# Mamba-style scan layer with grouped top-8 routed and shared experts

A Trainium2 kernel in raw Bass, and a series of changes to it. Each change is traced through the code, then its result is given.

`route_stage` and `scan_stage` normalise rows, choose experts and run the sequence scan; `plan_stage` then lists 128-row tiles with their expert and flags such as `fresh`, and `expert_stage` walks that list. For each new expert, six weight chunks pass through the three-slot ring `stage`; the scalar engine copies each to `w_hi[q]`, the vector engine writes the remainder to `w_lo[q]`, and `split_hi` and `split_lo` count those steps, `split_lo` starting at `NST - 1`. The tensor engine transposes gathered rows, forms gate, up and down products from the hi and lo parts, and the vector engine scales the result into `y[q]`. The Pool engine scatters the routing lists, gathers rows two tiles ahead into `xraw[q]`, and accumulates `y[q]` into `out` one DMA at a time under the semaphore `added`. Each engine runs its own stream, and semaphores alone order one engine against another.

## The inputs

The reference program's inputs, by name, type and shape:

~~~text
L0_attn_feat_patch: float32 [2, 4096, 1024]
L0_attn_ln_w: float32 [1024]
L0_attn_ln_b: float32 [1024]
L0_attn_in_proj_W: float32 [96, 1024]
L0_attn_conv_w: float32 [96, 1, 3]
L0_attn_conv_b: float32 [96]
L0_attn_x_proj_W: float32 [38, 96]
L0_attn_dt_proj_W: float32 [96, 6]
L0_attn_dt_proj_b: float32 [96]
L0_attn_A_log: float32 [96, 16]
L0_attn_D_param: float32 [96]
L0_attn_out_proj_W: float32 [1024, 96]
L0_ffn_router_w: float32 [1024, 32]
L0_ffn_router_bias: float32 [32]
L0_ffn_w_gate: float32 [32, 1024, 512]
L0_ffn_w_up: float32 [32, 1024, 512]
L0_ffn_w_down: float32 [32, 512, 1024]
L0_ffn_sw_gate: float32 [1024, 1024]
L0_ffn_sw_up: float32 [1024, 1024]
L0_ffn_sw_down: float32 [1024, 1024]
~~~

## The kernel

This version passes the check below. Parts that the changes do not touch are left out, as marked.

~~~python
import concourse.bass as bass
from concourse import mybir
from contextlib import ExitStack
F32 = mybir.dt.float32
F32R = mybir.dt.float32r
BF16 = mybir.dt.bfloat16
I32 = mybir.dt.int32
U32 = mybir.dt.uint32
ALU = mybir.AluOpType
ACT = mybir.ActivationFunctionType
AX = mybir.AxisListType
P = 128
H = 1024
KH = H // P
E, G, TKG, K = 32, 8, 4, 8
EG = E // G
I = 512
KI = I // P
SH = 2
D, N, R = 96, 16, 6
PG = P // N
NG = D // PG
C = 512
J = C // P
EPS = 1e-5
ROUTED_SCALE = 2.5
NCH = 6
NST = 3
WC = 2048
PLAN = 5 * P
PLAN_STEPS = 23
def wait_apart(eng, passed, sem, value):
    eng.wait_ge(sem, value)
    eng.sem_inc(passed, 1)
class Steps:
    def __init__(self, eng, sem, base=0, passed=None):
        self.eng, self.sem, self.base, self.passed, self.n = eng, sem, base, passed, 0
    def __call__(self, ins, apart=False):
        self.n += 1
        ins.then_inc(self.sem, 1)
        if apart:
            wait_apart(self.eng, self.passed, self.sem, self.base + self.n)
        else:
            self.eng.wait_ge(self.sem, self.base + self.n)
def bc(ap, axis, shape):
    return ap.unsqueeze(axis).to_broadcast(shape)
def route_stage(nc, T, B, io):
    (x, xn_d, base_d, out, table, rw, ipw, lnw, lnb, rbias, zT, cnt_base, slots, payload) = io
    NC = T // C
    CPB = NC // B
    FILL = 512
    FILLS = 16 * (E * T // (P * FILL) + SH + 3)
    with ExitStack() as ctx:
        def sb(name, shape, dt=F32):
            return ctx.enter_context(nc.sbuf_tensor(name, shape, dt))
        def ring(name, shape, dt=F32):
            return [sb(f"{name}{i}", shape, dt) for i in range(2)]
        def pb(name, shape, dt=F32):
            return ctx.enter_context(nc.psum_tensor(name, shape, dt))
        def sem(name):
            return ctx.enter_context(nc.semaphore(name))
# ... lines 62 to 123 left out
        const_loaded = sem("const_loaded")
        dve_passed = sem("dve_passed")
        iotas = sem("iotas")
        fills = sem("fills")
# ... lines 128 to 156 left out
        def _(sp):
            def rows(dram, c):
                return dram[bass.ds(c * C, C)].rearrange("(j p) h -> p j h", p=P)
            def load(c, i):
                sp.dma_start(xt[i][:], rows(x, c)).then_inc(x_loaded[i], 16)
            def store(c, i, n):
                sp.wait_ge(xn_ready, n * J)
                sp.dma_start(rows(xn_d, c), xn[i][:]).then_inc(xn_stored[i], 16)
                sp.wait_ge(base_ready, n)
                sp.dma_start(rows(base_d, c), bs[:]).then_inc(base_stored, 16)
# ... lines 167 to 175 left out
            for c in range(E * T // span):
                sp.dma_start(table[c * span:(c + 1) * span].rearrange("(p f) w -> p f w", p=P),
                             fill[:]).then_inc(fills, 16)
            sp.dma_start(table[(E + SH) * T:(E + SH) * T + C], fill[0:1]).then_inc(fills, 16)
            for s in range(SH):
                sp.dma_start(table[(E + s) * T:(E + s + 1) * T].rearrange("(p f) w -> p f w", p=P),
                             shared_fill[:]).then_inc(fills, 16)
# ... lines 183 to 236 left out
            def evacuate(c, n):
                for j in range(J):
                    for h in range(2):
                        act.wait_ge(tp_ready, c * (2 * J) + 2 * j + h + 1)
                        nc.scalar.activation(xnT[j % 2][:, h * 4:h * 4 + 4], tp[h][:], ACT.Copy)\
                            .then_inc(tp_free, 1)
            def choose(c, i):
                act.wait_ge(lg_ready, c * J + J)
                nc.scalar.activation(score[i][:], lg[i][:, :, 0:E], ACT.Sigmoid).then_inc(score_ready, 1)
            def border(c):
                at = (c + 1) * (C + 2)
                act.wait_ge(zp_ready, c + 1)
                nc.scalar.activation(zT[0:D, bass.ds(at + 1, C)], zp[0:D], ACT.Copy)
                nc.scalar.activation(zT[0:D, bass.ds(at - 1, 1)], zp[0:D, 0:1], ACT.Copy)
                nc.scalar.activation(zT[0:D, bass.ds(at + C + 2, 1)], zp[0:D, C - 1:C], ACT.Copy)\
                    .then_inc(zp_free, 1)
# ... lines 253 to 275 left out
            def transposes(c, j, i):
                pe.wait_ge(xn_ready, c * J + j + 1)
                for h in range(2):
                    pe.wait_ge(tp_free, c * (2 * J) + 2 * j + h + 1)
                    for k in range(4):
                        last = nc.tensor.transpose(tp[h][:, k], xn[i][:, j, (h * 4 + k) * P:(h * 4 + k + 1) * P],
                                                   ident[:])
                    last.then_inc(tp_ready, 1)
            def project(c, j, i):
                pe.wait_ge(tp_free, c * (2 * J) + 2 * j + 4)
                if j == 0:
                    pe.wait_ge(lg_free, c + 1)
                for k in range(KH):
                    last = nc.tensor.matmul(lg[i][:, j], xnT[j % 2][:, k], wcat[:, k], start=k == 0,
                                            stop=k == KH - 1)
                last.then_inc(lg_ready, 1)
            def forward(c, i):
                transposes(c, 0, i)
                for j in range(J):
                    project(c, j, i)
                    if j + 1 < J:
                        transposes(c, j + 1, i)
            def rest(c):
                pe.wait_ge(z_ready, c + 1)
                pe.wait_ge(zp_free, c + 1)
                for j in range(J):
                    last = nc.tensor.transpose(zp[0:D, j * P:(j + 1) * P], z[:, j], ident[:])
                last.then_inc(zp_ready, 1)
                pe.wait_ge(sel_ready, c + 1)
                pe.wait_ge(rank_free, c + 1)
                for j in range(J):
                    for jj in range(j):
                        nc.tensor.matmul(rank[:, j * E:(j + 1) * E], ones_b[:], sel[:, jj], start=jj == 0,
                                         stop=False)
                    nc.tensor.matmul(rank[:, j * E:(j + 1) * E], tri[:], sel[:, j], start=j == 0, stop=True)
                for j in range(J):
                    last = nc.tensor.matmul(rank[:, J * E:J * E + E], ones_b[:], sel[:, j], start=j == 0,
                                            stop=j == J - 1)
                last.then_inc(rank_ready, 1)
# ... lines 315 to 323 left out
        def _(dve):
# ... lines 325 to 342 left out
            LN = 4
            RT = 25
            def norms(c, i, loads, stored):
                s = Steps(dve, ln_step, c * LN, dve_passed)
                dve.wait_ge(x_loaded[i], loads)
                for j in range(J):
# ... lines 349 to 372 left out
            def route(c, i):
                s = Steps(dve, rt_step, c * RT, dve_passed)
                dve.wait_ge(score_ready, c + 1)
                dve.wait_ge(rstd2_ready, c + 1)
# ... lines 377 to 464 left out
def scan_stage(nc, T, B, io):
    (base_d, out, zT, convw, convb, xpT, xpB, xpC, dtT, dtb, alog, dpar, opT) = io
    NC = T // C
    CPB = NC // B
    with ExitStack() as ctx:
        def sb(name, shape, dt=F32):
            return ctx.enter_context(nc.sbuf_tensor(name, shape, dt))
        def ring(name, shape, dt=F32):
            return [sb(f"{name}{i}", shape, dt) for i in range(2)]
        def pb(name, shape, dt=F32):
            return ctx.enter_context(nc.psum_tensor(name, shape, dt))
        def sem(name):
            return ctx.enter_context(nc.semaphore(name))
# ... lines 478 to 521 left out
        loaded = sem("loaded")
        dve_passed = sem("dve_passed")
        sp_passed = sem("sp_passed")
        consts = sem("consts")
# ... lines 526 to 541 left out
        y_acc = sem("y_acc")
        y_ready = sem("y_ready")
        op_ready = sem("op_ready")
        op_free = sem("op_free")
# ... lines 546 to 551 left out
        def _(sp):
            for dst, src in ((cw, convw), (cb, convb), (w_dt, xpT), (w_B, xpB), (w_C, xpC), (w_dtp, dtT),
                             (b_dt, dtb), (a_log, alog), (dp, dpar), (w_o, opT)):
                sp.dma_start(dst[:], src).then_inc(loaded, 16)
            with sp.Fori(0, NC) as c:
                for j in range(J):
                    sp.dma_start(bs[j][:], base_d[bass.ds(c * C + j * P, P)]).then_inc(base_in[j], 16)
                for j in range(J):
                    sp.wait_ge(op_free, c * (2 * J) + 2 * j + 4)
                    sp.dma_start(out[bass.ds(c * C + j * P, P)], bs[j][:]).then_inc(base_out, 16)
                wait_apart(sp, sp_passed, base_out, c * (16 * J) + 16 * J)
# ... lines 563 to 587 left out
        def _(act):
            a = nc.scalar
            def silu(n, r):
                act.wait_ge(conv_ready, n + 1)
                act.wait_ge(y_ready, n + 1)
                a.activation(u[r][:], conv[:], ACT.Silu, bias=cb[:]).then_inc(u_ready, 1)
            def projected(n, r):
                act.wait_ge(proj_ready, n * 2 + 1)
                a.activation(dr[:], proj[0:R], ACT.Copy)
                a.activation(Bs[r][:], op[0][:], ACT.Copy)
                a.activation(Cs[r][:], op[1][:], ACT.Copy).then_inc(bc_ready, 1)
            def logs(n):
                act.wait_ge(pre_ready, n + 1)
                a.activation(ab[:], pre[:], ACT.Abs).then_inc(act_sp, 1)
                act.wait_ge(act_sp, n * 3 + 1)
                a.activation(ex[:], ab[:], ACT.Exp, scale=-1.0).then_inc(act_sp, 1)
                act.wait_ge(act_sp, n * 3 + 2)
                a.activation(ln[:], ex[:], ACT.Ln, bias=1.0).then_inc(act_sp, 1)
            def highs(n, r):
                act.wait_ge(delta_ready, n + 1)
                a.activation(d_hi[r][:], delta[:], ACT.Copy)
                a.activation(du_hi[r][:], du[:], ACT.Copy).then_inc(hi_ready, 1)
# ... lines 610 to 633 left out
        def _(pe):
# ... lines 635 to 638 left out
            def project(n, r):
                pe.wait_ge(u_ready, n + 1)
                pe.wait_ge(op_free, (n - 2) * (2 * J) + 2 if not isinstance(n, int) or n > 1 else 2)
                m(proj[0:R], w_dt[:], u[r][:], start=True, stop=True)
                m(op[0][:], w_B[:], u[r][:], start=True, stop=True)
                m(op[1][:], w_C[:], u[r][:], start=True, stop=True).then_inc(proj_ready, 1)
            def time_step(n):
                pe.wait_ge(bc_ready, n + 1)
                m(proj[0:D], w_dtp[:], dr[:], start=True, stop=True).then_inc(proj_ready, 1)
            def spread_to(c, r, q):
                n = c * NG + q
                pe.wait_ge(dA_ready, n + 1)
                pe.wait_ge(dBu_ready, n + 1)
                m(rep_d[q % 2][:], spread[:, q], d_hi[r][:], start=True, stop=False)
                m(rep_d[q % 2][:], spread[:, q], d_lo[r][:], start=False, stop=True)
                m(rep_u[q % 2][:], spread[:, q], du_hi[r][:], start=True, stop=False)
                m(rep_u[q % 2][:], spread[:, q], du_lo[r][:], start=False, stop=True).then_inc(rep_ready, 1)
            def out_half(c, n):
                j, h = n // 2, n % 2
                if n == 0:
                    pe.wait_ge(y_ready, c + 3)
                pe.wait_ge(op_free, c * (2 * J) + n + 1)
                m(op[h][:], yT[:, j * P:(j + 1) * P], w_o[:, h * 512:(h + 1) * 512], start=True,
                  stop=True).then_inc(op_ready, 1)
            def body(c, r, first=False):
                for q in range(NG):
                    if q + 2 < NG:
                        spread_to(c, r, q + 2)
                    else:
                        if q + 2 == NG:
                            pe.wait_ge(parts_ready, c + 2)
                        spread_to(c + 1, 1 - r, q + 2 - NG)
                    pe.wait_ge(hc_ready, c * NG + q + 3)
                    if q == 0 and not first:
                        pe.wait_ge(y_ready, c + 2)
                    m(yp[0:D], gather[:, q], hc[q % 2][:], start=q == 0, stop=q == NG - 1).then_inc(y_acc, 1)
                    if q == 1:
# ... lines 676 to 693 left out
        def _(dve):
# ... lines 695 to 703 left out
            dve.sem_inc(dA_free, 2)
            dve.sem_inc(y_ready, 2)
            ST = 11
            def convolve(n, wait=True):
                s = Steps(dve, dve_step, n * ST)
                at = (n + 1) * (C + 2)
                if wait:
                    dve.wait_ge(u_ready, n)
                s(v.tensor_scalar(conv[:], zT[0:D, bass.ds(at, C)], cw[:, 0:1], None, ALU.mult))
                s(v.scalar_tensor_tensor(out=conv[:], in0=zT[0:D, bass.ds(at + 1, C)], scalar=cw[:, 1:2],
                                         in1=conv[:], op0=ALU.mult, op1=ALU.add))
                v.scalar_tensor_tensor(out=conv[:], in0=zT[0:D, bass.ds(at + 2, C)], scalar=cw[:, 2:3],
                                       in1=conv[:], op0=ALU.mult, op1=ALU.add).then_inc(conv_ready, 1)
            def bias_dt(n):
                dve.wait_ge(proj_ready, n * 2 + 2)
                v.tensor_scalar(pre[:], proj[0:D], b_dt[:], None, ALU.add).then_inc(pre_ready, 1)
# ... lines 720 to 740 left out
            def lows(n, r):
                dve.wait_ge(hi_ready, n + 1)
                v.tensor_tensor(d_lo[r][:], delta[:], d_hi[r][:], ALU.subtract)
                v.tensor_tensor(du_lo[r][:], du[:], du_hi[r][:], ALU.subtract).then_inc(parts_ready, 1)
            def tail(c, r):
                dve.wait_ge(y_acc, c * NG + NG + 2)
                v.scalar_tensor_tensor(out=yT[:], in0=u[r][:], scalar=dp[:], in1=yp[0:D], op0=ALU.mult,
                                       op1=ALU.add).then_inc(y_ready, 1)
            def add_half(c, n):
                j, h = n // 2, n % 2
                if h == 0:
                    dve.wait_ge(base_in[j], c * 16 + 16)
                dve.wait_ge(op_ready, c * (2 * J) + n + 1)
                v.tensor_tensor(bs[j][:, h * 512:(h + 1) * 512], op[h][:],
                                bs[j][:, h * 512:(h + 1) * 512], ALU.add).then_inc(op_free, 1)
# ... lines 756 to 769 left out
                    if q == 0 and not first:
                        tail(c - 1, 1 - r)
                    if 4 <= q < 4 + 2 * J and not first:
                        add_half(c - 1, q - 4)
                    if q == 4:
                        bias_dt(c + 1)
                    if 5 <= q < 9:
                        softplus(c + 1, 1 - r, q - 5)
                    if q == 9:
                        convolve(c + 2)
            v.memset(state[:], 0.0).then_inc(state_set, 1)
            convolve(0, False)
            bias_dt(0)
            dve.wait_ge(bc_ready, 1)
            for part in range(4):
                softplus(0, 0, part)
            lows(0, 0)
            convolve(1)
            dve.wait_ge(state_set, 1)
            body(0, 0, True)
            body(1, 1)
            with dve.Fori(1, CPB // 2) as i:
                for r in range(2):
                    body(i * 2 + r, r)
            with dve.Fori(1, B) as b:
                dve.wait_ge(dA_free, b * (CPB * NG) + 2)
                v.memset(state[:], 0.0).then_inc(state_set, 1)
                wait_apart(dve, dve_passed, state_set, b + 1)
                with dve.Fori(0, CPB // 2) as i:
                    for r in range(2):
                        body(b * CPB + i * 2 + r, r)
            tail(NC - 1, 1)
            for n in range(2 * J):
                add_half(NC - 1, n)
def wait_past(eng, sem, value, passed=None):
    if not isinstance(value, int) or value > 0:
        if passed:
            wait_apart(eng, passed, sem, value)
        else:
            eng.wait_ge(sem, value)
def plan_stage(nc, T, cnt_base, plan, ahead, xn_d, table, plan_d, w_all):
    starts, experts, fresh, runs, kinds = plan
    NSH = SH * T // P
    NF = plan_d.shape[1] // P
    PAD = (E + SH) * T
    with ExitStack() as ctx:
        def sb(name, shape, dt=F32):
            return ctx.enter_context(nc.sbuf_tensor(name, shape, dt))
        reg_i = sb("reg_i", [P, E], I32)
        blk_i = sb("blk_i", [P, NF], I32)
        reg_f = sb("reg_f", [P, E])
        blk = sb("blk", [P, NF])
        cnt = sb("cnt", [P, E])
        cnt_int = sb("cnt_int", [P, E], I32)
        nblk = sb("nblk", [P, E])
        some = sb("some", [P, E])
        one = sb("one", [P, E])
        cum = sb("cum", [P, E])
        before = sb("before", [P, NF, E])
        part = sb("part", [P, NF, E])
        eid = sb("eid", [P, NF])
        first = sb("first", [P, NF])
        start = sb("start", [P, NF])
        idle = sb("idle", [P, NF])
        live = sb("live", [P, NF])
        rows_i = [sb(f"row{n}", [P, NF], I32) for n in range(5)]
        made = ctx.enter_context(nc.semaphore("made"))
        done = ctx.enter_context(nc.semaphore("done"))
        listed = ctx.enter_context(nc.semaphore("listed"))
        block = ctx.enter_context(nc.Block())
        @block.sync
        def _(sp):
            for q in range(NST):
                sp.dma_start(ahead["stage"][q][:], w_all[E * NCH + q]).then_inc(ahead["staged"][q], 16)
            for t in range(2):
                sp.dma_start(ahead["idx_g"][t][:], table[E * T + t * P:E * T + (t + 1) * P])\
                    .then_inc(ahead["idx_loaded"][t], 16)
            sp.wait_ge(done, PLAN_STEPS)
            for n in range(5):
# ... lines 849 to 854 left out
        def _(pool):
# ... lines 856 to 859 left out
            for t in range(2):
                pool.wait_ge(ahead["idx_loaded"][t], 16)
                g.indirect_dma_start(out=ahead["xraw"][t][:], out_offset=None, in_=xn_d,
                                     in_offset=bass.IndirectOffsetOnAxis(ap=ahead["idx_g"][t][:, 0:1], axis=0))\
# ... lines 864 to 867 left out
            g.iota(starts[:, 0:NSH], pattern=[[P, NSH]], base=E * T, channel_multiplier=0)
            g.iota(experts[:, 0:NSH].rearrange("p (a b) -> p a b", a=SH), pattern=[[1, SH], [0, T // P]],
                   base=E, channel_multiplier=0).then_inc(made, 1)
        @block.vector
        def _(dve):
# ... lines 873 to 875 left out
            v.memset(kinds[:, 0:NSH], 2)
            v.memset(fresh[:, 0:NSH], 0)
            v.memset(runs[:, 0:T // P], 0)
            s(v.memset(runs[:, T // P:NSH], 1))
            for n in range(SH):
                last = v.memset(fresh[:, n * (T // P):n * (T // P) + 1], 1)
            s(last)
            dve.wait_ge(made, 1)
# ... lines 884 to 897 left out
            s(v.tensor_reduce(start[:], part[:], AX.X, ALU.add))
            v.tensor_scalar(rows_i[3][:], start[:], float(SH), None, ALU.add)
            v.tensor_scalar(rows_i[1][:], eid[:], float(E - 1), None, ALU.min)
            v.tensor_scalar(idle[:], eid[:], float(E), None, ALU.is_ge)
# ... lines 902 to 913 left out
            assert s.n == PLAN_STEPS, s.n
def value_of(eng, row, t, top, least=0):
    return eng.value_load(row[0:1, bass.ds(t, 1)], min_val=least, max_val=top)
def expert_stage(nc, T, io, plan, ahead):
    (xn_d, out, table, w_all, slots, payload) = io
    starts, experts, fresh, runs, kinds = plan
    NSH = SH * T // P
    NB = NSH + T * K // P + E
    SC = 2 * K
    NSC = T // P * K // SC
    with ExitStack() as ctx:
        def sb(name, shape, dt=F32):
            return ctx.enter_context(nc.sbuf_tensor(name, shape, dt))
        def pb(name, shape, dt=F32):
            return ctx.enter_context(nc.psum_tensor(name, shape, dt))
        def sem(name):
            return ctx.enter_context(nc.semaphore(name))
        stage, staged, xraw, gathered = (ahead[name] for name in ("stage", "staged", "xraw", "gathered"))
        idx_g, idx_loaded, ident = (ahead[name] for name in ("idx_g", "idx_loaded", "ident"))
        idx_s = [sb(f"idx_s{i}", [P, 2], I32) for i in range(2)]
        w_hi = [sb(f"w_hi{q}", [P, WC], F32R) for q in range(NCH)]
        w_lo = [sb(f"w_lo{q}", [P, WC], F32R) for q in range(NCH)]
        x_hi = [sb(f"x_hi{i}", [P, KH, P], F32R) for i in range(2)]
        x_lo = [sb(f"x_lo{i}", [P, KH, P], F32R) for i in range(2)]
# ... lines 938 to 941 left out
        y = [sb(f"y{i}", [P, H]) for i in range(2)]
        slot_cur = sb("slot_cur", [P, SC], U32)
        payload_cur = sb("payload_cur", [P, SC, 2], I32)
        pg = pb("pg", [P, I])
        pu = pb("pu", [P, I])
        tx = [pb(f"tx{i}", [P, 4, P]) for i in range(2)]
        ta = pb("ta", [P, KI, P])
        pd = [pb(f"pd{i}", [P, 512]) for i in range(2)]
        pool_passed = sem("pool_passed")
        sp_passed = sem("sp_passed")
        act_passed = sem("act_passed")
        dve_passed = sem("dve_passed")
        pe_passed = sem("pe_passed")
        gate_done = sem("gate_done")
        up_done = sem("up_done")
        tx_done = sem("tx_done")
        ta_done = sem("ta_done")
        down_done = sem("down_done")
        sg_ready = sem("sg_ready")
        av_ready = sem("av_ready")
# ... lines 962 to 965 left out
        split_hi = sem("split_hi")
        split_lo = sem("split_lo")
        gu_weights = sem("gu_weights")
        down_weights = sem("down_weights")
        y_ready = sem("y_ready")
        added = sem("added")
        idx_copied = sem("idx_copied")
        columns_ready = sem("columns_ready")
        scattered = sem("scattered")
        block = ctx.enter_context(nc.Block())
        def through(eng, passed, tile, rest=None):
            def one(t, q):
                with eng.If(value_of(eng, kinds, t, 2) > 1):
                    tile(t, q)
                with eng.Else():
                    if rest:
                        with eng.If(value_of(eng, kinds, t, 2) > 0):
                            rest(t, q)
                        with eng.Else():
                            eng.sem_inc(passed, 1)
                    eng.sem_inc(passed, 1)
            for q in range(2):
                tile(q, q)
            with eng.Fori(1, NB // 2) as i:
                for q in range(2):
                    one(i * 2 + q, q)
        @block.sync
        def _(sp):
            def load(t, qs):
                e = value_of(sp, experts, t, E + SH - 1)
                run = value_of(sp, runs, t, E + SH, 1)
                for q in qs:
                    sp.wait_ge(split_lo, run * NCH + q)
                    sp.dma_start(stage[q % NST][:], w_all[bass.ds(e * NCH + q, 1)]
                                 .rearrange("a p c -> (a p) c")).then_inc(staged[q % NST], 16)
            def slots_of(t, q):
                first = value_of(sp, starts, t + 2, (E + SH) * T)
                sp.wait_ge(idx_copied, t + 1)
                sp.dma_start(idx_g[q][:], table[bass.ds(first, P)]).then_inc(idx_loaded[q], 16)
            def tile(t, q):
                slots_of(t, q)
                with sp.If(value_of(sp, fresh, t + 1, 1) > 0):
                    load(t + 1, (3, 4, 5))
                with sp.Else():
                    sp.sem_inc(sp_passed, 1)
                with sp.If(value_of(sp, fresh, t + 2, 1) > 0):
                    load(t + 2, (0, 1, 2))
                with sp.Else():
                    sp.sem_inc(sp_passed, 1)
                sp.sem_inc(sp_passed, 1)
            for q in range(NST):
                sp.wait_ge(split_lo, q + NST)
                sp.dma_start(stage[q][:], w_all[E * NCH + NST + q]).then_inc(staged[q], 16)
            for q in range(2):
                slots_of(q, q)
            with sp.Fori(1, NSH // 2 - 1) as i:
                for q in range(2):
                    tile(i * 2 + q, q)
            sp.wait_ge(scattered, NSC * SC * 16)
            with sp.Fori(NSH // 2 - 1, NB // 2) as i:
                for q in range(2):
                    with sp.If(value_of(sp, kinds, i * 2 + q, 2) > 1):
                        tile(i * 2 + q, q)
                    with sp.Else():
                        sp.sem_inc(sp_passed, 1)
        @block.gpsimd
        def _(pool):
            g = nc.gpsimd
            def scatter(n):
                if not isinstance(n, int):
                    wait_apart(pool, pool_passed, scattered, n * (SC * 16))
                g.tensor_copy(slot_cur[:], slots[:, bass.ds(n * SC, SC)])
                g.tensor_copy(payload_cur[:], payload[:, bass.ds(n * SC, SC)]).then_inc(columns_ready, 1)
                wait_apart(pool, pool_passed, columns_ready, n + 1)
                for j in range(SC):
                    g.indirect_dma_start(
                        out=table, out_offset=bass.IndirectOffsetOnAxis(ap=slot_cur[:, j:j + 1], axis=0),
                        in_=payload_cur[:, j], in_offset=None).then_inc(scattered, 16)
            def gather(t, q, half):
                wait_apart(pool, pool_passed, idx_loaded[q], half * 16 + 32)
                wait_apart(pool, pool_passed, tx_done, t * 2 + 2)
                g.indirect_dma_start(out=xraw[q][:], out_offset=None, in_=xn_d,
                                     in_offset=bass.IndirectOffsetOnAxis(ap=idx_g[q][:, 0:1], axis=0))\
                    .then_inc(gathered[q], 16)
            def add(t, q):
                wait_apart(pool, pool_passed, y_ready, t * 2 + 2)
                wait_past(pool, added, t * 16, pool_passed)
                g.indirect_dma_start(out=out, out_offset=bass.IndirectOffsetOnAxis(ap=idx_s[q][:, 0:1], axis=0),
                                     in_=y[q][:], in_offset=None, compute_op=ALU.add).then_inc(added, 16)
            def copied(t, q, half):
                wait_apart(pool, pool_passed, idx_loaded[q], half * 16 + 16)
                wait_past(pool, added, (t - 1) * 16, pool_passed)
                g.tensor_copy(idx_s[q][:], idx_g[q][:]).then_inc(idx_copied, 1)
            def tile(t, q, half):
                copied(t, q, half)
                wait_apart(pool, pool_passed, idx_copied, t + 1)
                gather(t, q, half)
                if not (isinstance(t, int) and t == 0):
                    add(t - 1, 1 - q)
            for q in range(2):
                tile(q, q, 0)
            scatter(0)
            with pool.Fori(1, NSC) as i:
                scatter(i)
                for q in range(2):
                    tile(i * 2 + q, q, i)
            with pool.Fori(NSC, NB // 2) as i:
                for q in range(2):
                    t = i * 2 + q
                    with pool.If(value_of(pool, kinds, t, 2) > 1):
                        tile(t, q, i)
                    with pool.Else():
                        with pool.If(value_of(pool, kinds, t, 2) > 0):
                            add(t - 1, 1 - q)
                            wait_apart(pool, pool_passed, added, t * 16)
                        with pool.Else():
                            pool.sem_inc(pool_passed, 1)
                        pool.sem_inc(pool_passed, 1)
        @block.scalar
        def _(act):
            a = nc.scalar
            def high(run, q):
                act.wait_ge(staged[q % NST], run * 32 + (16 * (q // NST) + 16))
                a.activation(w_hi[q][:], stage[q % NST][:], ACT.Copy).then_inc(split_hi, 1)
            def x_high(t, q, h):
                act.wait_ge(tx_done, t * 2 + h + 1)
                a.activation(x_hi[q][:, 4 * h:4 * h + 4], tx[h][:], ACT.Copy).then_inc(xh_ready, 1)
            def a_high(t):
                act.wait_ge(ta_done, t + 1)
                a.activation(a_hi[:], ta[:], ACT.Copy).then_inc(ah_ready, 1)
            def tile(t, q):
                if not (isinstance(t, int) and t == 0):
                    a_high(t - 1)
                act.wait_ge(gate_done, t + 1)
                wait_past(act, av_ready, t)
                a.activation(sg[:], pg[:], ACT.Silu).then_inc(sg_ready, 1)
                x_high(t + 1, 1 - q, 0)
                x_high(t + 1, 1 - q, 1)
                with act.If(value_of(act, fresh, t, 1) > 0):
                    run = value_of(act, runs, t, E + SH)
                    wait_past(act, down_done, t * 2)
                    for k in (4, 5):
                        high(run, k)
                with act.Else():
                    act.sem_inc(act_passed, 1)
                with act.If(value_of(act, fresh, t + 1, 1) > 0):
                    run = value_of(act, runs, t + 1, E + SH)
                    for k in range(4):
                        if k == 2:
                            act.wait_ge(up_done, t + 1)
                        high(run, k)
                with act.Else():
                    act.sem_inc(act_passed, 1)
                act.sem_inc(act_passed, 1)
            for k in range(4):
                high(0, k)
            for h in range(2):
                x_high(0, 0, h)
            through(act, act_passed, tile, lambda t, q: a_high(t - 1))
        @block.vector
        def _(dve):
            v = nc.vector
            def low(run, q):
                dve.wait_ge(split_hi, run * NCH + (q + 1))
                return v.tensor_tensor(w_lo[q][:], stage[q % NST][:], w_hi[q][:], ALU.subtract)\
                    .then_inc(split_lo, 1)
            def x_low(t, q, h):
                dve.wait_ge(xh_ready, t * 2 + h + 1)
                v.tensor_tensor(x_lo[q][:, 4 * h:4 * h + 4], tx[h][:], x_hi[q][:, 4 * h:4 * h + 4], ALU.subtract)\
                    .then_inc(xl_ready, 1)
            def a_low(t):
                dve.wait_ge(ah_ready, t + 1)
                v.tensor_tensor(a_lo[:], ta[:], a_hi[:], ALU.subtract).then_inc(al_ready, 1)
            def scaled(t, q, h):
                dve.wait_ge(down_done, t * 2 + h + 1)
                if h == 0:
                    dve.wait_ge(idx_copied, t + 1)
                    wait_past(dve, added, (t - 1) * 16)
                v.tensor_scalar(y[q][:, h * 512:(h + 1) * 512], pd[h][:], idx_s[q][:, 1:2].bitcast(F32), None,
                                ALU.mult).then_inc(y_ready, 1)
            def tile(t, q):
                begun = not (isinstance(t, int) and t == 0)
                if begun:
                    a_low(t - 1)
                x_low(t + 1, 1 - q, 0)
                dve.wait_ge(sg_ready, t + 1)
                dve.wait_ge(up_done, t + 1)
                wait_past(dve, ta_done, t)
                v.tensor_tensor(av[:], pu[:], sg[:], ALU.mult).then_inc(av_ready, 1)
                x_low(t + 1, 1 - q, 1)
                with dve.If(value_of(dve, fresh, t, 1) > 0):
                    run = value_of(dve, runs, t, E + SH)
                    for k in (4, 5):
                        low(run, k)
                    wait_apart(dve, dve_passed, split_lo, run * NCH + (6 + NST - 1))
                with dve.Else():
                    dve.sem_inc(dve_passed, 1)
                dve.sem_inc(down_weights, 1)
                with dve.If(value_of(dve, fresh, t + 1, 1) > 0):
                    run = value_of(dve, runs, t + 1, E + SH)
                    for k in range(4):
                        low(run, k)
                    wait_apart(dve, dve_passed, split_lo, run * NCH + (4 + NST - 1))
                with dve.Else():
                    dve.sem_inc(dve_passed, 1)
                dve.sem_inc(gu_weights, 1)
                if begun:
                    for h in range(2):
                        scaled(t - 1, 1 - q, h)
            def rest(t, q):
                a_low(t - 1)
                for h in range(2):
                    scaled(t - 1, 1 - q, h)
            dve.sem_inc(split_lo, NST - 1)
            for k in range(4):
                low(0, k)
            dve.wait_ge(split_lo, 4 + NST - 1)
            dve.sem_inc(gu_weights, 1)
            for h in range(2):
                x_low(0, 0, h)
            through(dve, dve_passed, tile, rest)
        @block.tensor
        def _(pe):
            m = nc.tensor.matmul
            def turn_rows(t, q, h, half):
                if h == 0:
                    pe.wait_ge(gathered[q], half * 16 + 16)
                wait_past(pe, xl_ready, (t - 1) * 2 + h + 1)
                for k in range(4):
                    last = nc.tensor.transpose(tx[h][:, k], xraw[q][:, (4 * h + k) * P:(4 * h + k + 1) * P],
                                               ident[:])
                last.then_inc(tx_done, 1)
            def product(dst, hi, lo, whi, wlo, cols, begin, end):
                m(dst, hi, whi[:, cols], start=begin, stop=False)
                m(dst, hi, wlo[:, cols], start=False, stop=False)
                return m(dst, lo, whi[:, cols], start=False, stop=end)
            def hidden(dst, q, base):
                for k in range(KH):
                    n, c = base + k // 4, k % 4 * I
                    last = product(dst[:], x_hi[q][:, k], x_lo[q][:, k], w_hi[n], w_lo[n], slice(c, c + I), k == 0,
                                   k == KH - 1)
                return last
            def down(t):
                pe.wait_ge(al_ready, t + 1)
                pe.wait_ge(down_weights, t + 1)
                wait_past(pe, y_ready, t * 2)
                for h in range(2):
                    for i in range(KI):
                        n, c = 4 + i // 2, i % 2 * H + h * 512
                        last = product(pd[h][:], a_hi[:, i], a_lo[:, i], w_hi[n], w_lo[n], slice(c, c + 512), i == 0,
                                       i == KI - 1)
                    last.then_inc(down_done, 1)
            def tile(t, q):
                pe.wait_ge(xl_ready, t * 2 + 2)
                pe.wait_ge(gu_weights, t + 1)
                wait_past(pe, sg_ready, t)
                hidden(pg, q, 0).then_inc(gate_done, 1)
                turn_rows(t + 1, 1 - q, 0, ahead_of(t, q))
                wait_past(pe, av_ready, t)
                hidden(pu, q, 2).then_inc(up_done, 1)
                turn_rows(t + 1, 1 - q, 1, ahead_of(t, q))
                if not (isinstance(t, int) and t == 0):
                    down(t - 1)
                pe.wait_ge(av_ready, t + 1)
                for i in range(KI):
                    last = nc.tensor.transpose(ta[:, i], av[:, i * P:(i + 1) * P], ident[:])
                last.then_inc(ta_done, 1)
            def ahead_of(t, q):
                return (t + 1) // 2 if isinstance(t, int) else (t - q) // 2 + q
            turn_rows(0, 0, 0, 0)
            turn_rows(0, 0, 1, 0)
            through(pe, pe_passed, tile, lambda t, q: down(t - 1))
def build(nc, A, T, B):
    rows = (E + SH) * T + C
    NT = SH * T // P + PLAN
    plan_d = nc.dram_tensor("tile_list", [5, PLAN], I32, kind="Internal").ap()
    xn_d = nc.dram_tensor("xn_rows", [T + P, H], F32, kind="Internal").ap()
    base_d = nc.dram_tensor("base_rows", [T, H], F32, kind="Internal").ap()
    table = nc.dram_tensor("slot_table", [rows, 2], I32, kind="Internal").ap()
    with ExitStack() as ctx:
        def sb(name, shape, dt):
            return ctx.enter_context(nc.sbuf_tensor(name, shape, dt))
        slots = sb("slots", [P, T // P * K], U32)
        payload = sb("payload", [P, T // P * K, 2], I32)
        plan = [sb(name, [1, NT], I32) for name in ("starts", "experts", "fresh", "runs", "kinds")]
        cnt_base = sb("cnt_base", [P, E], F32)
        with ExitStack() as part:
            zT = part.enter_context(nc.sbuf_tensor("zT", [P, (T // C + 3) * (C + 2)], F32))
            route_stage(nc, T, B, (A["x"], xn_d, base_d, A["out"], table, A["rw"], A["ipw"], A["lnw"], A["lnb"],
                                   A["rbias"], zT, cnt_base, slots, payload))
            scan_stage(nc, T, B, (base_d, A["out"], zT, A["convw"], A["convb"], A["xpT"], A["xpB"], A["xpC"],
                                  A["dtT"], A["dtb"], A["alog"], A["dpar"], A["opT"]))
        ahead = {"stage": [sb(f"stage{i}", [P, WC], F32) for i in range(NST)],
                 "xraw": [sb(f"xraw{i}", [P, H], F32) for i in range(2)],
                 "idx_g": [sb(f"idx_g{i}", [P, 2], I32) for i in range(2)], "ident": sb("ident2", [P, P], F32)}
        for name, n in (("staged", NST), ("gathered", 2), ("idx_loaded", 2)):
            ahead[name] = [ctx.enter_context(nc.semaphore(f"{name}{i}")) for i in range(n)]
        plan_stage(nc, T, cnt_base, plan, ahead, xn_d, table, plan_d, A["w_all"])
        expert_stage(nc, T, (xn_d, A["out"], table, A["w_all"], slots, payload), plan, ahead)
def layouts(x, ln_w, ln_b, in_proj_W, conv_w, conv_b, x_proj_W, dt_proj_W, dt_proj_b, A_log, D_param, out_proj_W,
            router_w, router_bias, w_gate, w_up, w_down, sw_gate, sw_up, sw_down):
    import numpy as np
    def halves(w):
        return w.reshape(H, SH, I).transpose(1, 0, 2)
    gate = np.concatenate([w_gate, halves(sw_gate)])
    up = np.concatenate([w_up, halves(sw_up)])
    down = np.concatenate([w_down, sw_down.reshape(SH, I, H)])
    n = E + SH
    gu = [w.reshape(n, 2, 4, P, I).transpose(0, 1, 3, 2, 4).reshape(n, 2, P, WC) for w in (gate, up)]
    dn = down.reshape(n, 2, 2, P, H).transpose(0, 1, 3, 2, 4).reshape(n, 2, P, WC)
    T = x.shape[0] * x.shape[1]
    return {
        "x": x.reshape(T, H), "rw": router_w, "ipw": in_proj_W.T, "lnw": ln_w.reshape(KH, P).T,
        "lnb": ln_b.reshape(KH, P).T, "rbias": router_bias, "convw": conv_w.reshape(D, 3),
        "convb": conv_b.reshape(D, 1), "xpT": x_proj_W[:R].T, "xpB": np.tile(x_proj_W[R:R + N].T, (1, PG)),
        "xpC": np.tile(x_proj_W[R + N:].T, (1, PG)), "dtT": dt_proj_W.T, "dtb": dt_proj_b.reshape(D, 1),
        "alog": A_log.reshape(NG, P).T, "dpar": D_param.reshape(D, 1), "opT": out_proj_W.T,
        "w_all": np.concatenate([*gu, dn], axis=1).reshape(n * NCH, P, WC),
    }
def kernel(**inputs):
# ... lines 1286 to 1292 left out
    B, L = names["x"].shape[:2]
    T = B * L
    nc = bacc.Bacc("TRN2", target_bir_lowering=False, num_devices=1)
    A = {k: nc.dram_tensor(f"in_{k}", v.shape, _mybir.dt.from_np(v.dtype), kind="ExternalInput").ap()
         for k, v in arrays.items()}
    A["out"] = nc.dram_tensor("out_rows", [T + P, H], F32, kind="ExternalOutput").ap()
# ... lines 1299 to 1302 left out
~~~

## The check

Each version is built for the chip and then run in the instruction-level simulator with its race detector on. The run must end, and the outputs must be finite and agree with the reference within bounds. A version can fail by a data race (a PSUM bank conflict among them), a semaphore race, a deadlock, NaN or inf, wrong values, a read of memory that it has not written, or a refusal by the build. The simulator fills memory that was never written with NaN and refuses most reads of bytes that still belong to an earlier tile.

## Change 1, to the kernel above

~~~diff
--- before.py
+++ after.py
@@ -801,12 +801,9 @@
             tail(NC - 1, 1)
             for n in range(2 * J):
                 add_half(NC - 1, n)
-def wait_past(eng, sem, value, passed=None):
+def wait_past(eng, sem, value):
     if not isinstance(value, int) or value > 0:
-        if passed:
-            wait_apart(eng, passed, sem, value)
-        else:
-            eng.wait_ge(sem, value)
+        eng.wait_ge(sem, value)
 def plan_stage(nc, T, cnt_base, plan, ahead, xn_d, table, plan_d, w_all):
     starts, experts, fresh, runs, kinds = plan
     NSH = SH * T // P
@@ -1033,7 +1030,7 @@
             g = nc.gpsimd
             def scatter(n):
                 if not isinstance(n, int):
-                    wait_apart(pool, pool_passed, scattered, n * (SC * 16))
+                    pool.wait_ge(scattered, n * (SC * 16))
                 g.tensor_copy(slot_cur[:], slots[:, bass.ds(n * SC, SC)])
                 g.tensor_copy(payload_cur[:], payload[:, bass.ds(n * SC, SC)]).then_inc(columns_ready, 1)
                 wait_apart(pool, pool_passed, columns_ready, n + 1)
@@ -1042,19 +1039,19 @@
                         out=table, out_offset=bass.IndirectOffsetOnAxis(ap=slot_cur[:, j:j + 1], axis=0),
                         in_=payload_cur[:, j], in_offset=None).then_inc(scattered, 16)
             def gather(t, q, half):
-                wait_apart(pool, pool_passed, idx_loaded[q], half * 16 + 32)
-                wait_apart(pool, pool_passed, tx_done, t * 2 + 2)
+                pool.wait_ge(idx_loaded[q], half * 16 + 32)
+                pool.wait_ge(tx_done, t * 2 + 2)
                 g.indirect_dma_start(out=xraw[q][:], out_offset=None, in_=xn_d,
                                      in_offset=bass.IndirectOffsetOnAxis(ap=idx_g[q][:, 0:1], axis=0))\
                     .then_inc(gathered[q], 16)
             def add(t, q):
-                wait_apart(pool, pool_passed, y_ready, t * 2 + 2)
-                wait_past(pool, added, t * 16, pool_passed)
+                pool.wait_ge(y_ready, t * 2 + 2)
+                wait_past(pool, added, t * 16)
                 g.indirect_dma_start(out=out, out_offset=bass.IndirectOffsetOnAxis(ap=idx_s[q][:, 0:1], axis=0),
                                      in_=y[q][:], in_offset=None, compute_op=ALU.add).then_inc(added, 16)
             def copied(t, q, half):
-                wait_apart(pool, pool_passed, idx_loaded[q], half * 16 + 16)
-                wait_past(pool, added, (t - 1) * 16, pool_passed)
+                pool.wait_ge(idx_loaded[q], half * 16 + 16)
+                wait_past(pool, added, (t - 1) * 16)
                 g.tensor_copy(idx_s[q][:], idx_g[q][:]).then_inc(idx_copied, 1)
             def tile(t, q, half):
                 copied(t, q, half)
@@ -1101,18 +1098,18 @@
                 a.activation(sg[:], pg[:], ACT.Silu).then_inc(sg_ready, 1)
                 x_high(t + 1, 1 - q, 0)
                 x_high(t + 1, 1 - q, 1)
-                with act.If(value_of(act, fresh, t, 1) > 0):
-                    run = value_of(act, runs, t, E + SH)
-                    wait_past(act, down_done, t * 2)
-                    for k in (4, 5):
-                        high(run, k)
-                with act.Else():
-                    act.sem_inc(act_passed, 1)
                 with act.If(value_of(act, fresh, t + 1, 1) > 0):
                     run = value_of(act, runs, t + 1, E + SH)
                     for k in range(4):
                         if k == 2:
                             act.wait_ge(up_done, t + 1)
+                        high(run, k)
+                with act.Else():
+                    act.sem_inc(act_passed, 1)
+                with act.If(value_of(act, fresh, t, 1) > 0):
+                    run = value_of(act, runs, t, E + SH)
+                    wait_past(act, down_done, t * 2)
+                    for k in (4, 5):
                         high(run, k)
                 with act.Else():
                     act.sem_inc(act_passed, 1)
@@ -1153,25 +1150,26 @@
                 wait_past(dve, ta_done, t)
                 v.tensor_tensor(av[:], pu[:], sg[:], ALU.mult).then_inc(av_ready, 1)
                 x_low(t + 1, 1 - q, 1)
+                if begun:
+                    scaled(t - 1, 1 - q, 0)
+                with dve.If(value_of(dve, fresh, t + 1, 1) > 0):
+                    run = value_of(dve, runs, t + 1, E + SH)
+                    for k in range(4):
+                        low(run, k)
+                    dve.wait_ge(split_lo, run * NCH + (4 + NST - 1))
+                with dve.Else():
+                    dve.sem_inc(dve_passed, 1)
+                dve.sem_inc(gu_weights, 1)
+                if begun:
+                    scaled(t - 1, 1 - q, 1)
                 with dve.If(value_of(dve, fresh, t, 1) > 0):
                     run = value_of(dve, runs, t, E + SH)
                     for k in (4, 5):
                         low(run, k)
-                    wait_apart(dve, dve_passed, split_lo, run * NCH + (6 + NST - 1))
+                    dve.wait_ge(split_lo, run * NCH + (6 + NST - 1))
                 with dve.Else():
                     dve.sem_inc(dve_passed, 1)
                 dve.sem_inc(down_weights, 1)
-                with dve.If(value_of(dve, fresh, t + 1, 1) > 0):
-                    run = value_of(dve, runs, t + 1, E + SH)
-                    for k in range(4):
-                        low(run, k)
-                    wait_apart(dve, dve_passed, split_lo, run * NCH + (4 + NST - 1))
-                with dve.Else():
-                    dve.sem_inc(dve_passed, 1)
-                dve.sem_inc(gu_weights, 1)
-                if begun:
-                    for h in range(2):
-                        scaled(t - 1, 1 - q, h)
             def rest(t, q):
                 a_low(t - 1)
                 for h in range(2):
~~~

The change turns most Pool `wait_apart` calls into plain `wait_ge`, and in the scalar and vector `tile` functions handles the next tile's chunks 0–3 before this tile's 4 and 5, splitting `scaled` around them. Two things are to be checked: whether each `indirect_dma_start` still follows every wait before it, and whether every `staged` count awaited by `high` is reachable when `fresh` marks adjacent tiles.

In `gather`, `pool.wait_ge(idx_loaded[q], half * 16 + 32)` and `pool.wait_ge(tx_done, t * 2 + 2)` keep their counts and stand before the DMA; `add` and `scatter` keep theirs too. The Trainium skill's page on DMA says that a semaphore wait happens on the issuing sequencer before dispatch, so every DMA still follows its waits.

Take an expert of run r with one 128-row block, so tiles t and t+1 are both fresh. Before the two `If` blocks, four chunks of run r are split: `split_hi` is 6r+4 and `split_lo`, which starts at 2, is 6r+6. `stage[1]` holds chunk 4 of run r, unread.

The scalar engine now takes run r+1 first. Chunk 0 passes, so `split_hi` is 6r+5. `high` of chunk 1 then waits for `staged[1]` at 32(r+1)+16, but only 32(r+1) has arrived. SP's load of it waits for `split_lo` at 6r+7. The vector engine, reordered likewise, sits in `low(run, 0)` waiting for `split_hi` at 6r+7. Chunks 4 and 5 stand behind the blocked scalar wait, so the circle closes.

Verdict: it deadlocks.

Result: the version deadlocked.

~~~text
DeadlockException: Deadlock detected!
simulate(): machine quiescent with 7 timeline(s) still parked — deadlock:
  Core 0: SP waits for DVE, DVE waits for ACT, ACT waits for SP.
  The program has branches, so an instruction said to be still to come may never run.
  Core 0: SP is stuck at I-7435 (FusedRegOps, just before kernel.py:996): split_lo (Sem191) is 96 and must be >= 97. DVE I-6440 (TensorTensor, kernel.py:1127) adds 1 on each pass of its loop, and DVE is stuck in that loop at I-6440; 11 more instructions would add to it.
  Core 0: DVE is stuck at I-6440 (TensorTensor, kernel.py:1127): split_hi (Sem190) is 95 and must be >= 97. ACT I-5943 (Activation, kernel.py:1086) adds 1 on each pass of its loop, and ACT is stuck in that loop at I-5945; 11 more instructions would add to it.
[cut]
~~~

## Change 2, to the kernel above

~~~diff
--- before.py
+++ after.py
@@ -1116,6 +1116,13 @@
                         high(run, k)
                 with act.Else():
                     act.sem_inc(act_passed, 1)
+                with act.If(value_of(act, fresh, t, 1) > 0):
+                    run = value_of(act, runs, t, E + SH)
+                    wait_past(act, down_done, t * 2)
+                    for k in (4, 5):
+                        high(run, k)
+                with act.Else():
+                    act.sem_inc(act_passed, 1)
                 act.sem_inc(act_passed, 1)
             for k in range(4):
                 high(0, k)
@@ -1153,6 +1160,18 @@
                 wait_past(dve, ta_done, t)
                 v.tensor_tensor(av[:], pu[:], sg[:], ALU.mult).then_inc(av_ready, 1)
                 x_low(t + 1, 1 - q, 1)
+                if begun:
+                    scaled(t - 1, 1 - q, 0)
+                with dve.If(value_of(dve, fresh, t + 1, 1) > 0):
+                    run = value_of(dve, runs, t + 1, E + SH)
+                    for k in range(4):
+                        low(run, k)
+                    dve.wait_ge(split_lo, run * NCH + 4)
+                with dve.Else():
+                    dve.sem_inc(dve_passed, 1)
+                dve.sem_inc(gu_weights, 1)
+                if begun:
+                    scaled(t - 1, 1 - q, 1)
                 with dve.If(value_of(dve, fresh, t, 1) > 0):
                     run = value_of(dve, runs, t, E + SH)
                     for k in (4, 5):
~~~

The change adds a second chunk 4–5 block to the scalar `tile`, and to the vector `tile` an earlier chunk 0–3 block, `gu_weights` increment and pair of `scaled` calls, keeping the originals. Two things are to be checked: whether `split_hi`, `split_lo`, `gu_weights` and `y_ready` advance as their waiters count, and whether `stage[q % NST]` holds the intended chunk at each `high` and `low`.

`split_hi` gains 4 before tile 0, then 2 in the old block and 2 in the new one: 8, where run 0 has six chunks. `gu_weights` gains two per tile against the tensor engine's `t + 1`. From tile 1, `scaled` runs four times, so `y_ready` gains 4 where `add` counts 2. These counts run ahead of their waiters.

In tile 0, `stage[1]` holds chunk 4 on both passes, since SP's next load there is chunk 1 of run 1, whose first `fresh` flag is at tile `T // P`. The source is right; the target is not safe.

`low(run, 4)` reads `w_hi[4]` after `split_hi` reaches 5. The second pass of `high(run, 4)` writes `w_hi[4]` again. Its `staged[1]` wait for 32 was met by the first pass, and `wait_past(act, down_done, t * 2)` emits nothing at t = 0. The last vector work the scalar engine's waits cover is `x_low(0, 0, 1)`, through `tx_done`. Read and rewrite of `w_hi[4]` are unordered: a data race in tile 0. The same bytes are rewritten there, but the surplus `y_ready`, met from tile 1, would release `add` early on a chip.

Verdict: it fails with a data race.

Result: the version failed with a data race.

~~~text
RaceCondition: Single-core race (core 0)
WRITE(w_hi4) without proper synchronization with prior op READ(w_hi4) which is DVE instruction #2529, but this WRITE is only synchronized with DVE instructions through #2525.
Prior Instruction I-6415 : DVE TensorTensor wait:S[split_hi]>=R[DVE_tmp_6412] out=[dt.float32r@w_lo4_set:[[2048, 128], [1, 2048]]] in=[dt.float32@stage1_set:[[2048, 128], [1, 2048]], dt.float32r@w_hi4_set:[[2048, 128], [1, 2048]]] op=AluOpType.subtract  update:S[split_lo]++1
Current Instruction I-5853 : ACT Activation wait:S[staged1]>=R[Activation_tmp_5850] out=[dt.float32r@w_hi4_set:[[2048, 128], [1, 2048]]] in=[dt.float32@stage1_set:[[2048, 128], [1, 2048]], 0, 1, 0] func=ActivationFunctionType.Copy  update:S[split_hi]++1
~~~

## Change 3, to the kernel above

~~~diff
--- before.py
+++ after.py
@@ -1157,7 +1157,7 @@
                     run = value_of(dve, runs, t, E + SH)
                     for k in (4, 5):
                         low(run, k)
-                    wait_apart(dve, dve_passed, split_lo, run * NCH + (6 + NST - 1))
+                    dve.wait_ge(split_lo, run * NCH + 6)
                 with dve.Else():
                     dve.sem_inc(dve_passed, 1)
                 dve.sem_inc(down_weights, 1)
~~~

The change replaces the `wait_apart` that ends the vector engine's chunk 4–5 block with a plain `dve.wait_ge` and lowers its `split_lo` count from `run * NCH + (6 + NST - 1)` to `run * NCH + 6`. Two things are to be checked: whether that count covers the writes of `w_lo[4]` and `w_lo[5]`, and whether a wait closing the `If` body holds back the `down_weights` increment.

`split_lo` starts at `NST - 1` = 2 and gains 1 per `low`. The new count `run * NCH + 6` therefore needs 6·run + 4 lows, which are chunks 0 to 3 of this run. An earlier wait on `run * NCH + (4 + NST - 1)`, the same number, has already passed. The new wait does not cover the writes of `w_lo[4]` and `w_lo[5]`.

The `dve.sem_inc(down_weights, 1)` after the `If` can thus fire while those writes run. The reader of `w_lo[4]` and `w_lo[5]` is `down(t)`, and it waits first for `pe.wait_ge(al_ready, t + 1)`. That increment is attached to `a_low(t)`, which the vector engine meets in its next tile, or in `rest`, behind both lows.

The vector queue is strict FIFO. `a_low(t)` is itself a Vector op, 512 columns long, behind `low(run, 5)`, and the matmuls wait for its increment. SP's loads still wait for increments carried by the lows themselves, and `expert_stage` only increments `dve_passed`. The products read finished weights.

Verdict: it passes the check.

Result: the version passed the check.
